# A change to a kernel

A Trainium2 kernel in raw Bass. Each change is traced through the code before it is run; then its result is given, and at the end why.

## The inputs

From the reference program:

~~~python
kernel_name = 'mk_cond_seq_d2_seqx_r4_29cc88'
~~~

The reference program's inputs, by name, type and shape:

~~~text
x: float32 [2, 1024, 288]
cond_1152: float32 [2, 288]
L0_cond_P: float32 [288, 64]
L0_cond_W: float32 [2016, 288]
L0_cond_b: float32 [2016]
L1_cond_qkv_w: float32 [288, 864]
L1_cond_qkv_b: float32 [864]
L1_cond_proj_w: float32 [288, 288]
L1_cond_proj_b: float32 [288]
L1_cond_fc1_w: float32 [288, 1152]
L1_cond_fc1_b: float32 [1152]
L1_cond_fc2_w: float32 [1152, 288]
L1_cond_fc2_b: float32 [288]
L1_cond_ada_w: float32 [288, 1728]
L1_cond_ada_b: float32 [1728]
~~~

## The kernel

This version passes the check below. Parts that the changes do not touch are left out, as marked.

~~~python
from contextlib import ExitStack
import concourse.bass as bass
from concourse import mybir
F32 = mybir.dt.float32
F16 = mybir.dt.float16
ALU = mybir.AluOpType
ACT = mybir.ActivationFunctionType
AX = mybir.AxisListType
B, T, D = 2, 1024, 288
R = 64
H, DH = 16, 18
MLP = 4 * D
P = 128
NT = B * T // P
CH = 512
NCH = B * T // CH
TPC = CH // P
BLK = ((0, 128), (128, 128), (256, 32))
NF = MLP // P
NSKEW = R * (R - 1) // 2
WTILES = 16
WROWS = NSKEW // WTILES
SQUARINGS = 16
FINE = 64.0
EPS = 1e-6
def build(nc, x, c, pmat, wskew, bskew, qkv_w, qkv_b, proj_w, proj_b, fc1_w, fc1_b, fc2_w, fc2_b, ada_w, ada_b, out):
    with ExitStack() as ctx:
        def sb(name, shape, dt=F32):
            return ctx.enter_context(nc.sbuf_tensor(name, shape, dt))
        def sem(name):
            return ctx.enter_context(nc.semaphore(name))
        psum = ctx.enter_context(nc.psum_tensor("psum", [P, 8, 512], F32))
        bank = [psum[:, i, :] for i in range(8)]
        X = sb("X", [P, NT, D])
        big = sb("big", [P, 22528])
        WL = big[0:WROWS, 0:WTILES * D].rearrange("p (t n) -> p t n", t=WTILES)
        o = WTILES * D
        ZT = big[:, 0:T]
        ROT = big[:, T:T + D].bitcast(F16).rearrange("p (s n) -> p s n", s=2)
        ZS = big[:, 5472:5472 + T].bitcast(F16).rearrange("p (s n) -> p s n", s=2)
        AD = big[:, T + D:T + 3 * D].rearrange("p (g n) -> p g n", g=2)
        ADA = big[:, o:o + 18 * D].rearrange("p (b n) -> p b n", b=3)
# ... lines 43 to 46 left out
        SWP = big[:, o:o + 3 * D].rearrange("p (b n) -> p b n", b=3)
        o += 3 * D
        WPG = big[:, WTILES * D:(WTILES + 3) * D].rearrange("p (b n) -> p b n", b=3)
        GATE0 = big[:, 12288:12288 + B * D].rearrange("p (b n) -> p b n", b=B)
        JUNK = big[0:WROWS, o:o + 4 * D].rearrange("p (a n) -> p a n", a=4)
        o += 6 * D
        assert o <= 22528 - 3 * B * T
        XT = big[:, 22528 - 3 * B * T:22528].rearrange("p (b t) -> p b t", b=3)
        stage = sb("stage", [P, 18 * D])
        SWQ = stage[:, 0:9 * D].rearrange("p (b n) -> p b n", b=3)
        SW2 = stage[:, 9 * D:18 * D].rearrange("p (b n) -> p b n", b=NF)
        WQ = sb("WQ", [P, 5, 3 * D], F16)
        WP = sb("WP", [P, B, 5, D], F16)
        W1 = sb("W1", [P, 5, MLP], F16)
        W2 = sb("W2", [P, 2, NF, D], F16)
        GATE = sb("GATE", [P, B, D])
        MOD = sb("MOD", [P, 4, 3, B])
# ... lines 64 to 69 left out
        def part(rows, *dims):
            n = 1
            for d in dims:
                n *= d
            a = scratch[0:rows, used[0]:used[0] + n]
            used[0] += n
            if len(dims) == 2:
                a = a.rearrange("p (a b) -> p a b", a=dims[0])
            if len(dims) == 3:
                a = a.rearrange("p (a b c) -> p a b c", a=dims[0], b=dims[1])
            return a
        VR = part(WROWS, 2, B, WTILES)
        BR = part(WROWS, WTILES)
        ADAB = part(1, 6 * D)
# ... lines 84 to 86 left out
        TWO = part(R, R)
        II = part(P, P)
        PS = part(P, 3, R)
        PT2 = part(P, D)
        CT = part(P, 3, B)
        SC = part(P, 3, 3, B)
        GA = part(P, 2 * R + 2)
        RI = part(P, R + 2)
        SG = part(P, R)
        RHO = part(R, R)
        ROWS = part(P, 4, R + 1)
        CO = part(P, R + 2)
        DJ = part(R, R)
        dg = part(R, 8)
        V2 = part(P, R)
        UP = part(R, B, R)
        NEGI = part(P, R)
        XX = part(P, 2 * R)
        YY = part(P, 2, 2 * R)
# ... lines 106 to 109 left out
        GATEB = scratch[0:1, o:o + 2 * D].rearrange("p (g n) -> p g n", g=2)
        SC32 = scratch[:, o + 2 * D:o + 2 * D + 96].rearrange("p (b n) -> p b n", b=3)
        ST = sb("ST", [P, 2, 8, NT])
        MV = sb("MV", [P, 2, NT, 2])
        BN = sb("BN", [P, 2, 6])
        SELV = sb("SELV", [P, 2 * DH], F16)
        ident16 = sb("ident16", [P, P], F16)
        MX = sb("MX", [P, NCH, 64])
        MRT = sb("MRT", [64, NCH, P], F16)
        RD = sb("RD", [P, 2, 2, 16])
        o = 0
        DX = D + 64
        XN = scratch[:, o:o + 2 * TPC * DX].rearrange("p (a t n) -> p a t n", a=2, t=TPC)
        o += 2 * TPC * DX
        T32 = scratch[:, o:o + 2 * CH].rearrange("p (a n) -> p a n", a=2)
        VG = scratch[:, 0:4 * CH].rearrange("p (a c g d) -> p a c g d", a=2, c=2, g=16)
        o += 2 * CH
        OT = [scratch[:, o + a_ * 5 * CH // 2:o + a_ * 5 * CH // 2 + CH] for a_ in range(2)]
        HT = scratch[:, o:o + 5 * CH].bitcast(F16).rearrange("p (a s n) -> p a s n", a=2, s=5)
        o += 5 * CH
        HV = scratch[:, o:o + 8 * D].bitcast(F16).rearrange("p (a h c s d) -> p a h c s d", a=4, h=H, c=2, s=2)
        assert o + 8 * D <= 4 * 2112 + 2 * D
        HQ = stage[:, 0:4096].bitcast(F16).rearrange("p (a w h c) -> p a w h c", a=TPC, w=2, h=H)
        TOK = scratch[:, 9312:9320]
        QKT = [big[:, 14336:22528].bitcast(F16).rearrange("p (w c) -> p w c", w=2),
               big[:, 0:8192].bitcast(F16).rearrange("p (w c) -> p w c", w=2)]
        VT = big[:, 8192:12288].bitcast(F16)
        E = big[:, 12288:12288 + 4 * CH].rearrange("p (a c n) -> p a c n", a=2, c=2)
        AO = stage[:, 0:NT * D].rearrange("p (b a e c d) -> p b a e c d", b=B, a=8, e=2, c=8)
        GT = [big[:, 0:NF * CH].bitcast(F16).rearrange("p (s f n) -> p s f n", s=2, f=NF),
              big[:, NF * CH:2 * NF * CH].bitcast(F16).rearrange("p (s f n) -> p s f n", s=2, f=NF)]
        G32 = big[:, 2 * NF * CH:2 * NF * CH + 2 * CH].rearrange("p (a n) -> p a n", a=2)
        YT = big[:, 2 * (NF + 1) * CH:2 * (NF + 1) * CH + 6 * D].rearrange("p (a n) -> p a n", a=6)
        B2ALL = stage[:, NT * D:NT * D + D]
        GB2 = scratch[:, 8704:8704 + B * D].rearrange("p (b n) -> p b n", b=B)
        gd = nc.dram_tensor("gate_rows", [2, B, D], F32, kind="Internal").ap()
        vd = nc.dram_tensor("skew_entries", [B, NSKEW], F32, kind="Internal").ap()
        in_p, in_c, in_w, in_br, in_ada, in_adab = (sem(n) for n in ("in_p", "in_c", "in_w", "in_br", "in_ada", "in_adab"))
        in_b2, x_bias = sem("in_b2"), sem("x_bias")
        gate_out, in_gate = sem("gate_out"), sem("in_gate")
        in_wq, in_wp, in_w1, in_w2 = (sem(n) for n in ("in_wq", "in_wp", "in_w1", "in_w2"))
        in_x = [sem(f"in_x{i}") for i in range(NCH)]
        consts = sem("consts")
        dense = sem("dense")
        pool_step = sem("pool_step")
        ct_clear = sem("ct_clear")
        silu_e = sem("silu_e")
        silu = sem("silu")
        row_psum = sem("row_psum")
        v_sum, v_all, v_out_done, up_clear, up_in = sem("v_sum"), sem("v_all"), sem("v_out_done"), sem("up_clear"), sem("up_in")
        gram = sem("gram")
        state0 = sem("state0")
        piv_row, piv_inv, coef, new = sem("piv_row"), sem("piv_inv"), sem("coef"), sem("new")
        rho_ready, row_ready = sem("rho_ready"), sem("row_ready")
        a_row, a_sign, two_ready = sem("a_row"), sem("a_sign"), sem("two_ready")
        fill_ready, fill_done = sem("fill_ready"), sem("fill_done")
        skew_psum, skew_ready = sem("skew_psum"), sem("skew_ready")
        exp_psum, exp_sb = sem("exp_psum"), sem("exp_sb")
        diag, root, basis = sem("diag"), sem("root"), sem("basis")
        rot_psum, rot_sb, z_split = sem("rot_psum"), sem("rot_sb"), sem("z_split")
        delta_ready, x_rot = sem("delta_ready"), sem("x_rot")
        weights = sem("weights")
        folded = sem("folded")
        mod_part = sem("mod_part")
        bn_s, stats, root2, scales = sem("bn_s"), sem("stats"), sem("root2"), sem("scales")
        ht_ones = sem("ht_ones")
        xn_ready, tr_ready, t32_ready, cast_done, split_done = (
            sem(n) for n in ("xn_ready", "tr_ready", "t32_ready", "cast_done", "split_done"))
        qk_ready, qk_high, qk_low = sem("qk_ready"), sem("qk_high"), sem("qk_low")
        att_const = sem("att_const")
        col_ready, col_done, dve_col_done = sem("col_ready"), sem("col_done"), sem("dve_col_done")
        vcol_ready, vcol_done = sem("vcol_ready"), sem("vcol_done")
        mr_psum, mr_ready = sem("mr_psum"), sem("mr_ready")
        max_in = [sem(f"max_in{i}") for i in range(NCH)]
        mx_ready, mx_used = sem("mx_ready"), sem("mx_used")
        s_ready, exp_done = sem("s_ready"), sem("exp_done")
        vg_psum, vg_ready, pv_ready, o_sum, o_norm = (sem(n) for n in ("vg_psum", "vg_ready", "pv_ready", "o_sum", "o_norm"))
        proj_ready, proj_mul, x_mid = sem("proj_ready"), sem("proj_mul"), sem("x_mid")
        fc1_ready, gelu_sb, g_high, g_low = sem("fc1_ready"), sem("gelu_sb"), sem("g_high"), sem("g_low")
        fc2_ready, y_mul, y_ready = sem("fc2_ready"), sem("y_mul"), sem("y_ready")
        y_out = [sem(f"y_out{i}") for i in range(6)]
        xn_main = sem("xn_main")
        vg_clear, ot_ready, o_turned = sem("vg_clear"), sem("ot_ready"), sem("o_turned")
        PIV = [bank[0], bank[1]]
        SPREAD = [bank[2], bank[5]]
        FILL = [bank[3], bank[4]]
        EXPM = bank[6]
        MISC = bank[7]
        TWOP, BELOW, IIP, ROTP = MISC[R:P, 0:R], MISC[:, 2 * R:3 * R + 2], bank[2][:, 0:2 * R], bank[5]
        UPPER, LOWER = slice(0, R), slice(R, P)
        XB = [bank[2], bank[3], bank[7], bank[4]]
        BRP = SPREAD[1][0:WROWS, D:D + WTILES]
        work = ["P'", (0, 0), (0, 1), (0, 2), (2, 0), (2, 1), (2, 2), (1, 0), (1, 1), (1, 2), (3, 0), (3, 1), (3, 2),
                "ada 0", "ada 1", (0, 3), (1, 3), "mod"]
        A_STEP = {"P'": 3, "ada 0": 1, "mod": 2, "ada 1": 1}
        ZT_AT = 34
        ADA_ROWS = ((0, 1, 3, 4), (2, 5))
        FG = len(work) - 1
        ADA1 = work.index("ada 1")
        XDONE = [work.index((i + 2, 2)) + 1 for i in range(2)]
        pieces = []
        for n, w in enumerate(work):
            pieces += [(n, p_) for p_ in range({"P'": 6, "mod": 3}.get(w, 4 if w[0] == "a" else 6 if w[1] == 3 else 4))]
        last_piece = {n: i for i, (n, _) in enumerate(pieces)}
        ROWS_AT = 4
        PRELUDE, KEEP, SHORT, THIN = 2, 320, 192, 96
        LAG = 2
        EXP_AT = 44
        piece_at, k, short, thin = [], 7, set(range(ROWS_AT, ROWS_AT + 3)), set()
        for n, w in enumerate(work):
            zt = w in ((0, 3), (1, 3))
            each = 1 if zt else A_STEP.get(w, 4)
            if zt:
                k = max(k, ZT_AT)
            mine = [k + i // each for i in range(sum(1 for m, _ in pieces if m == n))]
            (thin if zt else short).update(mine)
            piece_at += mine
            k = mine[-1] + 1
        def skew_now(k):
            n = B * (k - 7) if k < 12 else 5 + k - 7
            return range(n, min(n + (2 if k < 12 else 1), B * WTILES)) if k >= 7 else range(0)
        V_END = 33
        NEXP = 3 + SQUARINGS
        LAST = max(piece_at[-1] + 3, EXP_AT + NEXP + 3, R + 1)
        assert sum(len(skew_now(k)) for k in range(V_END + 1)) == B * WTILES
        assert all(piece_at[last_piece[work.index((i, 3))]] >= V_END for i in range(2))
        TURN1_AT = {2 * NCH: (3, 5, 7), 2 * NCH + 1: (5, 7, 8), 2 * NCH + 2: (3, 5, 7)}
        TURN_AT = ((5, 6, 7), (2, 4, 6), (2, 4, 6), ())
        DELTA_AT = ((4, 5, 6, 7), (1, 3, 5, 7))
        FC2_AT = (2, 4, 6, 8)
        def modulated(n):
            return n if n < NCH else n - NCH
        TRB = [bank[0], bank[1]]
        TR3 = [bank[0], bank[1], bank[4]]
        TR0 = [bank[0], bank[1], bank[7]]
        QB = [bank[7], bank[5], bank[6]]
        MXB, VB, PO = [bank[3], bank[4]], [bank[2], bank[7]], [bank[5], bank[6]]
        SB = [[bank[0], bank[1]], MXB]
        OB = VB
        FB = [bank[2], bank[3], bank[4]]
        YB = [bank[5], bank[6]]
        PARTS = ((0, 0, P), (1, 1, P), (2, 0, P), (3, 1, P), (0, 2, P), (1, 3, P), (4, 4, 98))
        TILES = (0, 2, 1, 3)
        NQ = 3 * TPC
        UB, CB = [bank[2], bank[5]], [bank[6], bank[7]]
        UNITS = 16 * B
        HALF = P // 2
        QSCALE = 8.0
        RANGE = 16.0
        MROW = 16.0
        MASK = (240.0, -60000.0)
        HALVES = 3 * DH
        MROWS = HALVES + 8
        jobs, slots = [], {}
        for pr in range(2 * NCH):
            for k in range(12 if pr < NCH else 8):
                slots.setdefault(6 * pr + 7 + k // 2, []).append(len(jobs))
                jobs.append((pr, k // 4, k % 4))
            for n in (0, 1):
                if pr == (4, 6)[n]:
                    slots.setdefault((36, 48)[n], []).append(len(jobs))
                    jobs.append(("max", n))
        JOB = {j: i for i, j in enumerate(jobs)}
        BY_DVE = [j[0] == 2 * NCH - 1 and i % 2 == 1 for i, j in enumerate(jobs)]
        NDVE = sum(BY_DVE)
        def copied(i):
            return (dve_col_done if BY_DVE[i] else col_done), sum(v == BY_DVE[i] for v in BY_DVE[:i + 1])
        AHEAD = {24 + 3 * s_: s_ for s_ in range(8)}
        LATER = {st: 1 for st in range(8)}
        ROWS_LATER, ROWS_BANK = {4: 2, 8: 3}, {4: VB[0], 8: MXB[0]}
        PAIRED = 10
        DVE_AT = 9
        FILL_AT = {1: CB[1], 2: CB[1], 49: UB[1], 50: UB[1], 51: UB[1], 52: UB[1]}
        EXP_TABLE_AT = 3 * NQ - 1
        NSLOT = 6 * 2 * NCH + 7 + 4
        assert max(slots) < NSLOT
        def unit(gu):
            n, i = divmod(gu, NQ)
            return n, i // 3, TILES[i // 3], i % 3
        def later(st):
            return [8 + sum(LATER.get(i, 0) for i in range(st)) + k for k in range(LATER.get(st, 0))]
        NORMS = [(0, TPC * n, TPC) for n in range(NCH)] + [(1, 0, TPC), (1, TPC, TPC), (1, 8, 8)]
        def operand(s_, c_, w, g, rows):
            b, u = divmod(s_, 16)
            return QKT[b][R * c_:R * c_ + rows, w, P * (4 * u + g):P * (4 * u + g + 1)]
        def small(s_, c_, w, g, e):
            b, u = divmod(s_, 8)
            at = P * (8 * u + g) + HALF * e
            return QKT[b][R * c_:R * c_ + MROWS, w, at:at + HALF]
        def columns(dst, first, q):
            return dst[:, P * first:P * (first + 16)].rearrange("p (v h m) -> p h v m", v=32, h=H)[:, 4 * q:4 * q + 4]
        block = ctx.enter_context(nc.Block())
        @block.sync
        def _(sp):
            for b, (r0, n) in enumerate(BLK):
                sp.dma_start(PS[0:n, b, :], pmat[r0:r0 + n, :]).then_inc(in_p, 16)
            sp.wait_ge(ct_clear, 1)
            for b, (r0, n) in enumerate(BLK):
                sp.dma_start(CT[0:n, b, :], c[:, r0:r0 + n].rearrange("b p -> p b"), allow_slow_non_contiguous=True).then_inc(in_c, 16)
            sp.dma_start(BR, bskew.rearrange("(p t) -> p t", p=WROWS)).then_inc(in_br, 16)
            sp.dma_start(WL, wskew.rearrange("(p t) n -> p t n", p=WROWS)).then_inc(in_w, 16)
            for i in (0, 2, 1, 3):
                b, a = divmod(TPC * i, 8)
                sp.dma_start(X[:, TPC * i:TPC * i + TPC, :], x[b].rearrange("(p a) d -> p a d", a=8)[:, a:a + TPC, :]).then_inc(in_x[i], 16)
            def staged(w, bias, dst, s_):
                sp.dma_start(dst[:, 0:2, :], w[0:2 * P, :].rearrange("(b p) n -> p b n", p=P)).then_inc(s_, 16)
                for g in range(3):
                    sp.dma_start(dst[32 * g:32 * g + 32, 2, :], w[2 * P:D, :]).then_inc(s_, 16)
                for g in range(2):
                    sp.dma_start(dst[96 + g:97 + g, 2, :], bias.rearrange("(a n) -> a n", a=1)).then_inc(s_, 16)
            staged(qkv_w, qkv_b, SWQ, in_wq)
            sp.dma_start(ADAB[:, :], ada_b.rearrange("(a n) -> a n", a=1)).then_inc(in_adab, 16)
            sp.dma_start(GATEB[:, :, :], ada_b.rearrange("(a g v n) -> a g v n", a=1, g=2, v=3)[:, :, 2, :]).then_inc(in_adab, 16)
            for b, (r0, n) in enumerate(BLK):
                sp.dma_start(ADA[0:n, b, :], ada_w[r0:r0 + n, :]).then_inc(in_ada, 16)
            staged(proj_w, proj_b, SWP, in_wp)
            staged(fc1_w, fc1_b, SW1, in_w1)
            sp.dma_start(SW2, fc2_w.rearrange("(b p) n -> p b n", p=P)).then_inc(in_w2, 16)
            sp.wait_ge(v_all, 1)
            sp.dma_start(vd.rearrange("b (p t) -> p b t", p=WROWS), VR[:, 1]).then_inc(v_out_done, 16)
            sp.wait_ge(v_out_done, 16)
            sp.wait_ge(up_clear, 1)
            for i in range(0, R - 1, 2):
                at, rows = i * (2 * R - 1 - i) // 2, min(2, R - 1 - i)
                src = bass.AP(tensor=vd.tensor, offset=vd.offset + at, ap=[[R - 2 - i, rows], [NSKEW, B], [1, R - 1 - i]])
                sp.dma_start(UP[i:i + rows, :, i + 1:R], src, allow_slow_non_contiguous=True).then_inc(up_in, 16)
            sp.wait_ge(weights, 5)
            src = bass.AP(tensor=fc2_b.tensor, offset=fc2_b.offset, ap=[[0, P], [1, D]])
            sp.dma_start(B2ALL, src).then_inc(in_b2, 16)
            sp.wait_ge(fill_done, ADA1 + 1)
            for g in range(2):
                sp.dma_start(gd[g], AD[32 * g:32 * g + B, 1, :]).then_inc(gate_out, 16)
            sp.wait_ge(gate_out, 32)
            for g, dst in ((0, GATE0), (1, GATE)):
                src = bass.AP(tensor=gd.tensor, offset=gd.offset + g * B * D, ap=[[0, P], [1, B * D]])
                sp.dma_start(dst.rearrange("p b n -> p (b n)"), src).then_inc(in_gate, 16)
            def max_row(n):
                if n < 2:
                    sp.wait_ge(*copied(JOB[("max", n)]))
                else:
                    sp.wait_ge(mr_ready, n - 1)
                for c_ in range(2):
                    at = 32 * P * (n % 2)
                    row = QKT[n // 2][R * c_ + MROWS:R * c_ + MROWS + 1, 0, at:at + 32 * P]
                    sp.dma_start(row.rearrange("p (u j) -> p u j", u=32), MRT[32 * c_:32 * c_ + 32, n, :]).then_inc(max_in[n], 16)
            for n in range(NCH):
                max_row(n)
            for t in range(NT):
                sp.wait_ge(y_ready, t + 1)
                sp.dma_start(out[t // 8].rearrange("(p a) d -> p a d", a=8)[:, t % 8, :], YT[:, t % 6, :]).then_inc(y_out[t % 6], 16)
            for j in range(6):
                sp.wait_ge(y_out[j], 16 * len(range(j, NT, 6)))
        @block.gpsimd
        def _(pool):
            steps = [0]
            def chain(ins):
                steps[0] += 1
                ins.then_inc(pool_step, 1)
                pool.wait_ge(pool_step, steps[0])
            pool.memset(CT[:, :, :], 0.0).then_inc(ct_clear, 1)
            chain(pool.memset(ident[:, :], 0.0))
            chain(pool.memset(below[:, :], -1.0))
            chain(pool.memset(GA[LOWER, :], 0.0))
            chain(pool.affine_select(out=ident[:, :], in_=ident[:, :], compare_op=ALU.not_equal, fill=1.0, base=0,
                                     pattern=[[-1, P]], channel_multiplier=1))
            for g in range(2):
                half = below[R * g:R * g + R, :]
                chain(pool.affine_select(out=half, in_=half, compare_op=ALU.is_gt, fill=0.0, base=LAG * g,
                                         pattern=[[-1, R + 2]], channel_multiplier=1))
            chain(pool.memset(SC32[:, :, :], 0.0))
            chain(pool.memset(ones[:, :], 1.0))
            chain(pool.tensor_scalar(TWO, ident[0:R, 0:R], 2.0, None, ALU.mult))
            pool.tensor_copy(GA[UPPER, R:2 * R], ident[0:R, 0:R]).then_inc(consts, 1)
            pool.wait_ge(consts, 1)
            for g in range(2):
                at = slice(R * g, R * g + R)
                chain(pool.tensor_scalar(NEGI[at, :], ident[at, at], -1.0, None, ALU.mult))
            pool.memset(UP[:, :, :], 0.0).then_inc(up_clear, 1)
            for g in range(2):
                for h in range(2):
                    chain(pool.tensor_copy(II[R * g:R * g + R, R * h:R * h + R], ident[R * g:R * g + R, R * g:R * g + R]))
            chain(pool.tensor_copy(order.rearrange("p (v m) -> p v m", v=16), ident.rearrange("p (m v) -> p v m", m=8)))
            for e in range(2):
                chain(pool.tensor_copy(pairs.rearrange("p (h e m) -> p e h m", h=H, e=2)[:, e],
                                       ident[:, P // 2 * e:P // 2 * e + P // 2].rearrange("p (h m) -> p h m", h=H)))
            pool.memset(MOD[:, :, :, :], 0.0).then_inc(consts, 1)
            pool.wait_ge(consts, 2)
            chain(pool.memset(lowrow[:, :], 0.0))
            chain(pool.memset(lowrow[64:P, :], -1.0))
            chain(pool.affine_select(out=lowrow[96:P, :], in_=lowrow[96:P, :], compare_op=ALU.not_equal, fill=0.0, base=0,
                                     pattern=[[0, 1]], channel_multiplier=1))
            for c_ in range(2):
                at = 2 * DH * c_
                chain(pool.tensor_tensor(SELV[:, DH * c_:DH * c_ + DH], ident[:, at:at + DH], ident[:, at + DH:at + 2 * DH], ALU.add))
            for src, dst, n, s_ in ((SWQ, WQ, 3 * D, in_wq), (SW1, W1, MLP, in_w1)):
                pool.wait_ge(s_, 96)
                chain(pool.tensor_scalar(src[:, 0:2, :], src[:, 0:2, :], FINE, None, ALU.mult))
                chain(pool.tensor_copy(dst[:, 0:2, :], src[:, 0:2, :]))
                pool.tensor_tensor(dst[:, 2:4, :], src[:, 0:2, :], dst[:, 0:2, :], ALU.subtract).then_inc(weights, 1)
                r = slice(0, 98)
                chain(pool.tensor_scalar(src[r, 2, :], src[r, 2, :], FINE, None, ALU.mult))
                chain(pool.tensor_copy(dst[r, 4, :], src[r, 2, :]))
                chain(pool.tensor_scalar(dst[r, 4, :], dst[r, 4, :], lowrow[r, :], None, ALU.mult))
                pool.tensor_tensor(dst[r, 4, :], src[r, 2, :], dst[r, 4, :], ALU.add).then_inc(weights, 1)
            pool.wait_ge(in_w2, 16)
            chain(pool.tensor_scalar(SW2, SW2, FINE, None, ALU.mult))
            chain(pool.tensor_copy(W2[:, 0], SW2))
            pool.tensor_tensor(W2[:, 1], SW2, W2[:, 0], ALU.subtract).then_inc(weights, 1)
            chain(pool.tensor_copy(TOK, ident[:, 0:8]))
            for j in range(1, 16):
                chain(pool.tensor_tensor(TOK, TOK, ident[:, 8 * j:8 * j + 8], ALU.add))
            for i in range(TPC):
                hot = TOK.unsqueeze(1).broadcast_to([P, H, 8])
                chain(pool.tensor_scalar(HQ[:, i, 0, :, HALVES:MROWS], hot, MASK[0], None, ALU.mult))
                chain(pool.tensor_scalar(HQ[:, i, 1, :, HALVES:MROWS], hot, -MASK[1], MASK[1], ALU.mult, ALU.add))
                chain(pool.memset(HQ[:, i, 0, :, MROWS:R], 0.0))
# ... lines 426 to 467 left out
        def _(pe):
            def clock(out, left, cols):
                pe.matmul(out[:, 0:cols], left, left[:, 0:1].broadcast_to([P, cols]), start=True, stop=True)
# ... lines 471 to 525 left out
            def skew_matrix():
                pe.wait_ge(consts, 2)
                pe.wait_ge(up_in, 16 * (R // 2))
                pe.matmul(IIP, ident[:, :], II[:, :], start=True, stop=True)
                for b in range(B):
                    o_ = EXPM[R * b:R * b + R, 0:R]
                    pe.matmul(o_, ident[0:R, 0:R], UP[:, b, :], start=True, stop=False)
                    mm = pe.matmul(o_, UP[:, b, :], NEGI[UPPER, :], start=False, stop=True)
                mm.then_inc(skew_psum, 1)
            def exp_step(n):
                if n == 0:
                    pe.wait_ge(skew_ready, 2)
                pe.wait_ge(exp_sb, n + 1)
                src = YY[:, n % 2, :]
                for h in range(2):
                    cols = slice(R * h, R * h + R)
                    for b in range(B):
                        g = slice(R * b, R * b + R)
                        lhs = (XX if n < 3 else src)[g, R - R * h:2 * R - R * h]
                        mm = pe.matmul(EXPM[g, cols], lhs, src[g, cols], start=True, stop=True)
                mm.then_inc(exp_psum, 1)
# ... lines 547 to 591 left out
            def kept(t):
                if t == 1:
                    pe.wait_ge(fill_done, FG + 1)
                pe.matmul(XB[t][:, 0:D], ident[:, :], X[:, t, :], start=True, stop=False)
# ... lines 596 to 628 left out
                for z, r in ((0, 0), (1, 0), (0, 1))[parts]:
                    if t == 0 and r:
                        pe.wait_ge(rot_sb, 4)
                    mm = pe.matmul(out[:, 0:D], ZS[g, z, P * a:P * a + P], ROT[g, r, :], start=t >= TPC and z + r == 0, stop=r == 1)
                    if r:
                        mm.then_inc(delta_ready, 1)
            def turn(n, blocks=(0, 1, 2)):
                attended = NCH <= n < 2 * NCH
                if attended:
                    pe.wait_ge(o_norm, 8 * ((n - NCH) // 2 + 1))
                for b in blocks:
                    r0, k = BLK[b]
                    idx = 3 * n + b
                    f = TR3[b] if attended else TR0[b] if n == 0 else TRB[idx % 2]
                    if NCH < n < 2 * NCH or idx in (6 * NCH, 6 * NCH + 1):
                        pe.wait_ge(split_done, idx - 2)
                    elif idx > 2 and n != NCH:
                        pe.wait_ge(cast_done, idx - 1)
                    for j in range(TPC):
                        cols = slice(P * j, P * j + P)
                        rows = 96 if b == 2 else P
                        if b == 0 and not attended:
                            pe.wait_ge(xn_main, TPC * modulated(n) + j + 1)
                        if b == 2 and not attended:
                            pe.wait_ge(xn_ready, modulated(n) + 1)
                        if n < NCH:
                            mm = pe.transpose(f[0:rows, cols], XN[:, n % 2, j, r0:r0 + rows], order[:, :])
                            continue
                        if not attended:
                            mm = pe.transpose(f[0:rows, cols], XN[:, n % 2, j, r0:r0 + rows], ident[:, :])
                            continue
                        at = D * (TPC * (n - NCH) + j) + r0
                        if b < 2:
                            mm = pe.transpose(f[:, cols], stage[:, at:at + P], pairs[:, :])
                        else:
                            for g in range(3):
                                mm = pe.matmul(f[32 * g:32 * g + 32, cols], stage[:, at:at + 32], pairs[:, :], start=True, stop=True)
                    mm.then_inc(tr_ready, 1)
            def maxima(s_):
                if s_ % 2 == 0:
                    for q in (2, 3):
                        pe.wait_ge(*copied(JOB[(s_ // 2, 1, q)]))
                if s_ == 0:
                    pe.wait_ge(x_rot, NT)
                else:
                    pe.wait_ge(mx_used, s_)
                for g in range(8):
                    for e in range(2):
                        for c_ in range(2):
                            mm = pe.matmul(MXB[c_][HALF * e:HALF * e + HALF, HALF * g:HALF * g + HALF], small(s_, c_, 0, g, e),
                                           small(s_, c_, 1, g, e), start=True, stop=True)
                mm.then_inc(mx_ready, 1)
            def max_turn(out, n):
                pe.wait_ge(mx_used, 4 * (n + 1))
                return pe.transpose(out[0:64, 0:P], MX[:, n, :], ident[:, :])
            def v_columns(out, pr, q):
                for hh in range(4):
                    mm = pe.matmul(out[0:4 * DH, P * hh:P * hh + P],
                                   HV[:, 2 * (pr // 2 % 2) + pr % 2, 4 * q + hh].rearrange("p c s d -> p (c s d)"), ident16[:, :],
                                   start=True, stop=True)
                return mm
            def job(i):
                if i == 0:
                    pe.wait_ge(att_const, 1)
                if i >= 2:
                    pe.wait_ge(*copied(i - 2))
                out = CB[i % 2]
                if jobs[i][0] == "max":
                    max_turn(out, jobs[i][1]).then_inc(col_ready, 1)
                    return
                pr, w, q = jobs[i]
                pe.wait_ge(qk_low, 6 * pr + 3 + w + 1)
                if w == 2:
                    mm = v_columns(out, pr, q)
                else:
                    for hh in range(4):
                        for c_ in range(2):
                            mm = pe.matmul(out[R * c_:R * c_ + R, P * hh:P * hh + P], HQ[:, 2 * (pr % 2) + c_, w, 4 * q + hh, :],
                                           ident16[:, :], start=True, stop=True)
                mm.then_inc(col_ready, 1)
            def qkv(gu):
                n, i, a, w = unit(gu)
                if gu % NQ == 0:
                    pe.wait_ge(split_done, 3 * n + 2)
                    if n == 0:
                        pe.wait_ge(weights, 2)
                        pe.wait_ge(ht_ones, 2)
                if gu >= 2:
                    pe.wait_ge(qk_low, gu - 1)
                for p_, (a_, w_, r) in enumerate(PARTS):
                    if gu % NQ == 0 and p_ == 6:
                        pe.wait_ge(split_done, 3 * n + 3)
                    mm = pe.matmul(UB[gu % 2][:, 0:D], HT[0:r, n % 2, a_, P * a:P * a + P], WQ[0:r, w_, D * w:D * w + D],
                                   start=(p_ == 0), stop=(p_ == 6))
                mm.then_inc(qk_ready, 1)
            for t, parts in ((0, slice(0, 2)), (1, slice(0, 2)), (0, slice(2, 3)), (1, slice(2, 3)), (2, slice(0, 3)), (3, slice(0, 3))):
                delta(t, parts)
            for _ in range(3):
                clock(PIV[1], ident[:, :], 2 * P)
            for t in range(TPC, TPC + 2):
                delta(t)
                clock(PIV[1], ident[:, :], 2 * P)
            turn(0)
            for t in range(TPC + 2, 2 * TPC):
                delta(t)
                clock(CB[0], ident[:, :], 2 * P)
            for gu in range(NSLOT):
                n, m = divmod(gu, NQ)
                if n < NCH:
                    if m in TURN_AT[n]:
                        turn(n + 1, (TURN_AT[n].index(m),))
                    qkv(gu)
                for i in slots.get(gu, ()):
                    job(i)
                if gu in FILL_AT:
                    if gu == NQ * NCH + 1:
                        pe.wait_ge(qk_low, NQ * NCH)
                    clock(FILL_AT[gu], ident[:, :], P)
                if gu in AHEAD:
                    maxima(AHEAD[gu])
                if n + 2 < NCH and m in DELTA_AT[n]:
                    delta(TPC * (n + 2) + DELTA_AT[n].index(m))
            def scores(s_):
                if s_ % 8 == 0:
                    pe.wait_ge(max_in[s_ // 8], 32)
                if 1 <= s_ <= PAIRED:
                    pe.wait_ge(exp_done, s_)
                if s_ > PAIRED:
                    pe.wait_ge(exp_done, s_ - 1)
                    pe.wait_ge(mr_ready, 2)
                for g in range(4):
                    for c_ in range(2):
                        mm = pe.matmul(SB[s_ % 2 if s_ > PAIRED else 0][c_][:, P * g:P * g + P], operand(s_, c_, 1, g, MROWS + 1),
                                       operand(s_, c_, 0, g, MROWS + 1), start=True, stop=True)
                mm.then_inc(s_ready, 1)
            def v_late(w, q):
                pe.wait_ge(vg_ready, w)
                if q >= 2:
                    pe.wait_ge(vcol_done, 4 * (w - 4) + q - 1)
                v_columns(VB[q % 2], w, q).then_inc(vcol_ready, 1)
            def v_groups(w):
                if w < 4:
                    pe.wait_ge(*copied(JOB[(w, 2, 3)]))
                else:
                    pe.wait_ge(vcol_done, 4 * (w - 4) + 4)
                if w >= 2:
                    pe.wait_ge(o_norm, 2 * (w - 1))
                for g in range(16):
                    at, to = P * (16 * (w % 4) + g), 2 * DH * (g % 8)
                    mm = pe.matmul(VB[g // 8][:, to:to + 2 * DH], VT[0:4 * DH, at:at + P], SELV[0:4 * DH, :], start=True, stop=True)
                mm.then_inc(vg_psum, 1)
            def values(s_):
                w, q = divmod(s_, 4)
                pe.wait_ge(exp_done, s_ + 1)
                if q == 0:
                    pe.wait_ge(vg_ready, w + 1)
                for c_ in range(2):
                    if q == 0 and w:
                        pe.wait_ge(ot_ready, 2 * w + c_ - 1)
                    for g in range(4):
                        mm = pe.matmul(PO[c_][32 * g:32 * g + 32, P * q:P * q + P], VG[:, w % 2, c_, 4 * q + g, :],
                                       E[:, s_ % 2, c_, P * g:P * g + P], start=True, stop=True)
                mm.then_inc(pv_ready, 1)
            def turn_values(w):
                pe.wait_ge(vg_ready, min(w + 2, UNITS // 4))
                if w == 0:
                    pe.wait_ge(mr_ready, 1)
                if w:
                    pe.wait_ge(o_norm, 2 * w)
                if 4 <= w + 2 < UNITS // 4:
                    pe.wait_ge(vcol_done, 4 * (w - 2) + 4)
                for c_ in range(2):
                    pe.wait_ge(ot_ready, 2 * w + c_ + 1)
                    for q in range(4):
                        mm = pe.transpose(OB[c_][:, P * q:P * q + P], OT[c_][:, P * q:P * q + P], ident[:, :])
                    mm.then_inc(o_turned, 1)
            pe.wait_ge(cast_done, 3 * NCH)
            pe.wait_ge(*copied(JOB[(NCH - 1, 2, 3)]))
            scores(0)
            pe.wait_ge(col_done, len(jobs) - NDVE)
            pe.wait_ge(dve_col_done, NDVE)
            v_groups(0)
            for st in range(UNITS + 3):
                if 1 <= st < UNITS:
                    scores(st)
                for s_ in later(st):
                    maxima(s_)
                if 1 <= st <= UNITS:
                    values(st - 1)
                if st in ROWS_LATER:
                    pe.wait_ge(vg_ready, st // 4 + 1)
                    max_turn(ROWS_BANK[st], ROWS_LATER[st]).then_inc(mr_psum, 1)
                if st % 4 < 2 and 4 <= st // 4 + 1 < UNITS // 4:
                    for q in range(2 * (st % 4), 2 * (st % 4) + 2):
                        v_late(st // 4 + 1, q)
                if st >= 4 and st % 4 == 2:
                    turn_values(st // 4 - 1)
                if st % 4 == 3 and st // 4 + 1 < UNITS // 4:
                    v_groups(st // 4 + 1)
            def project(n):
                pe.wait_ge(split_done, 3 * n + 2)
                if n == NCH:
                    pe.wait_ge(folded, 2 * B)
                for j in range(TPC):
                    t = TPC * (n - NCH) + j
                    if t >= 3:
                        pe.wait_ge(proj_mul, t - 2)
                    for p_, (a_, w_, r) in enumerate(PARTS):
                        if j == 0 and p_ == 6:
                            pe.wait_ge(split_done, 3 * n + 3)
                        mm = pe.matmul(QB[t % 3][:, 0:D], HT[0:r, n % 2, a_, P * j:P * j + P], WP[0:r, t // 8, w_, :], start=(p_ == 0), stop=(p_ == 6))
                    mm.then_inc(proj_ready, 1)
            turn(NCH)
            for n in range(NCH, 2 * NCH):
                turn(n + 1)
                project(n)
            def fc1(n):
                pe.wait_ge(split_done, 3 * n + 2)
                if n == 2 * NCH:
                    pe.wait_ge(weights, 4)
                for m in range(NF):
                    if m in TURN1_AT.get(n, ()):
                        turn(n + 1, (TURN1_AT[n].index(m),))
                    idx = NF * (n - 2 * NCH) + m
                    if idx >= 3:
                        pe.wait_ge(gelu_sb, idx - 2)
                    if n > 2 * NCH and m in FC2_AT:
                        fc2(n - 1, FC2_AT.index(m))
                    for p_, (a_, w_, r) in enumerate(PARTS):
                        if m == 0 and p_ == 6:
                            pe.wait_ge(split_done, 3 * n + 3)
                        mm = pe.matmul(FB[idx % 3], W1[0:r, w_, P * m:P * m + P], HT[0:r, n % 2, a_, :], start=(p_ == 0), stop=(p_ == 6))
                    mm.then_inc(fc1_ready, 1)
            def fc2(n, j):
                c_ = n - 2 * NCH
                if c_ == 0:
                    pe.wait_ge(weights, 5)
                g = GT[c_ % 2]
                t = TPC * c_ + j
                if t >= 2:
                    pe.wait_ge(y_mul, t - 1)
                cols = slice(P * j, P * j + P)
                for f in range(NF):
                    if j == 0:
                        pe.wait_ge(g_low, NF * c_ + f + 1)
                    for a_, w_ in ((0, 0), (1, 0), (0, 1)):
                        mm = pe.matmul(YB[t % 2][:, 0:D], g[:, a_, f, cols], W2[:, w_, f, :], start=(f == 0 and a_ + w_ == 0), stop=(f == NF - 1 and w_ == 1))
                mm.then_inc(fc2_ready, 1)
            for n in range(2 * NCH, 3 * NCH):
                fc1(n)
            for j in range(TPC):
                fc2(3 * NCH - 1, j)
        @block.scalar
        def _(act):
            act.wait_ge(in_c, 48)
            act.activation(SC[:, 0], CT[:, :, :], ACT.Exp, scale=-1.0).then_inc(silu_e, 1)
            def fill_out(n):
                act.wait_ge(fill_ready, n + 1)
                f = FILL[n % 2]
                if work[n] == "P'":
                    cp = act.copy(PT2[:, :], f[:, 0:D])
                elif work[n] == "mod":
                    act.wait_ge(consts, 2)
                    fv = f[:, 0:3 * P].rearrange("p (m v b) -> p v m b", m=3, v=4)[:, :, :, 0:B]
                    for q in range(2):
                        cp = act.activation(MOD[:, q:4:2, 0:2, :], fv[:, q:4:2, 0:2, :], ACT.Copy, scale=FINE, bias=FINE * q)
                        for rep in range(3):
                            cp = act.activation(MOD[32 * rep:32 * rep + 32, q:4:2, 2, :], fv[0:32, q:4:2, 2, :], ACT.Copy, scale=FINE, bias=FINE * q)
                            if rep < 2 or q == 0:
                                cp.then_inc(mod_part, 1)
                elif work[n][0] == "a":
                    g = int(work[n][-1])
                    rows = 32 * len(ADA_ROWS[g])
                    if g:
                        act.mul(AD[0:32, 1, :], f[0:32, 0:D], FINE).then_inc(mod_part, 1)
                        cp = act.mul(AD[32:64, 1, :], f[32:64, 0:D], 1.0 / (FINE * FINE))
                    else:
                        cp = act.copy(AD[0:rows, g, :], f[0:rows, 0:D])
                else:
                    i, b = work[n]
                    if b < 3:
                        k = BLK[b][1]
                        cp = act.copy(XT[0:k, b, CH * i:CH * i + CH], f[0:k, :])
                    else:
                        act.wait_ge(v_all, 1)
                        cp = act.mul(ZT[:, CH * i:CH * i + CH], f[:, :], 1.0 / RANGE)
                cp.then_inc(fill_done, 1)
            for k in range(LAST + 1):
                if k < R - 1:
                    act.wait_ge(piv_inv, k + 1)
                    act.activation(RHO[:, k:k + 1], RI[UPPER, k:k + 1], ACT.Sqrt, scale=1.0).then_inc(rho_ready, 1)
# ... lines 920 to 933 left out
            def norm_root(q):
                l, t0, k = NORMS[q]
                act.wait_ge(stats, q + 1)
                act.activation(ST[:, l, 1, t0:t0 + k], ST[:, l, 0, t0:t0 + k], ACT.Sqrt).then_inc(root2, 1)
# ... lines 938 to 1011 left out
            def exponentials(s_):
                act.wait_ge(s_ready, s_ + 1)
                if s_ >= 2:
                    act.wait_ge(pv_ready, s_ - 1)
                act.activation(E[:, s_ % 2, :, :], psum[:, 3:5, :] if s_ > PAIRED and s_ % 2 else psum[:, 0:2, :], ACT.Exp, scale=DH ** -0.5 / (QSCALE * QSCALE)).then_inc(exp_done, 1)
            def v_out(w):
                act.wait_ge(vg_psum, w + 1)
                if w == 0:
                    act.wait_ge(vg_clear, 2)
                if w >= 2:
                    act.wait_ge(pv_ready, 4 * w - 4)
                for v in range(2):
                    cp = act.mul(VG[:, w % 2, :, 8 * v:8 * v + 8, 0:DH],
                                 VB[v][:, 0:16 * DH].rearrange("p (g c d) -> p c g d", g=8, c=2), 1.0 / QSCALE)
                cp.then_inc(vg_ready, 1)
            def values_out(w):
                act.wait_ge(pv_ready, 4 * w + 4)
                if w >= 1:
                    act.wait_ge(o_turned, 2 * w)
                for c_ in range(2):
                    act.copy(OT[c_], PO[c_]).then_inc(ot_ready, 1)
            for st in range(UNITS + 1):
                if st < UNITS:
                    exponentials(st)
                if st == 0:
                    v_out(0)
                if st in ROWS_LATER:
                    act.wait_ge(mr_psum, ROWS_LATER[st] - 1)
                    act.mul(MRT[:, ROWS_LATER[st], :], ROWS_BANK[st][0:64, 0:P], 1.0 / MROW).then_inc(mr_ready, 1)
                if st < DVE_AT:
                    if st >= 4 and st % 4 == 0:
# ... lines 1043 to 1045 left out
            def product_out(t):
                act.wait_ge(proj_ready, t + 1)
                if t >= 6:
                    act.wait_ge(x_mid, t - 5)
                act.mul(YT[:, t % 6, :], QB[t % 3][:, 0:D], 1.0 / (FINE * FINE)).then_inc(proj_mul, 1)
# ... lines 1051 to 1062 left out
            def gelu(n):
                for m in range(NF):
                    if m in TURN1_AT.get(n, ()):
                        turn_out(n + 1, 1, (TURN1_AT[n].index(m),))
                    if n == 2 * NCH + 1 and m == 2:
                        norm_root(NCH + 2)
                    idx = NF * (n - 2 * NCH) + m
                    act.wait_ge(fc1_ready, idx + 1)
                    if idx >= 2:
                        act.wait_ge(g_low, idx - 1)
                    act.activation(G32[:, idx % 2, :], FB[idx % 3], ACT.Gelu, scale=1.0 / (FINE * FINE)).then_inc(gelu_sb, 1)
# ... lines 1074 to 1076 left out
        def _(dve):
# ... lines 1078 to 1083 left out
            def silu_cond():
                dve.wait_ge(silu_e, 1)
                dve.tensor_scalar(SC[:, 1], SC[:, 0], 1.0, None, ALU.add).then_inc(silu_e, 1)
                dve.wait_ge(silu_e, 2)
                dve.reciprocal(SC[:, 2], SC[:, 1]).then_inc(silu_e, 1)
                dve.wait_ge(silu_e, 3)
                dve.tensor_tensor(SC32[:, :, 0:B], SC[:, 2], CT[:, :, :], ALU.mult).then_inc(silu, 1)
            def skew_entries(k):
                for n in skew_now(k):
                    if n == 0:
                        dve.wait_ge(in_w, 16)
                        dve.wait_ge(row_psum, 2)
                    if n >= 4:
                        dve.wait_ge(v_sum, n - 3)
                    t, b = divmod(n, B)
                    dve.tensor_tensor_reduce(JUNK[:, n % 4, :], WL[:, t, :], SPREAD[b][0:WROWS, 0:D], 1.0, 0.0, ALU.mult, ALU.add,
                                             VR[:, 0, b, t:t + 1]).then_inc(v_sum, 1)
            def sign(j):
                dve.scalar_tensor_tensor(out=SG[LOWER, j:j + 1], in0=GA[LOWER, j + LAG:j + LAG + 1], scalar=0.0, in1=TWOP[:, j:j + 1],
                                         op0=ALU.is_ge, op1=ALU.mult).then_inc(a_sign, 1)
# ... lines 1104 to 1171 left out
            def stat(l, t):
                idx = NT * l + t
                if t >= 2 or l:
                    dve.wait_ge(bn_s, 2 * idx - 2)
                dve.bn_stats(BN[:, t % 2, :], XB[t][:, 0:D] if t < TPC and l == 0 else X[:, t, :]).then_inc(bn_s, 1)
                dve.wait_ge(bn_s, 2 * idx + 1)
                dve.bn_aggr(MV[:, l, t, :], BN[:, t % 2, :]).then_inc(bn_s, 1)
            def norm_var(q):
                l, t0, k = NORMS[q]
                dve.wait_ge(bn_s, 2 * (NT * l + t0 + k))
                dve.tensor_scalar(ST[:, l, 0, t0:t0 + k], MV[:, l, t0:t0 + k, 1], EPS, None, ALU.add).then_inc(stats, 1)
# ... lines 1183 to 1197 left out
            def source(n, l, tiles=range(TPC)):
                if 2 <= n < NCH or n >= 2 * NCH + 2:
                    dve.wait_ge(tr_ready, 3 * n - 3)
                for j in tiles:
                    t = TPC * (n % NCH) + j
                    dve.tensor_scalar(XN[:, n % 2, j, 0:D], X[:, t, :], MV[:, l, t, 0:1], ST[:, l, 6, t:t + 1],
                                      ALU.subtract, ALU.mult).then_inc(xn_main, 1)
                if tiles[-1] < TPC - 1:
                    return
                dve.wait_ge(xn_main, TPC * (modulated(n) + 1))
                dve.tensor_copy(XN[:, n % 2, :, D:DX].rearrange("p t (a c) -> p t a c", a=2),
                                XN[:, n % 2, :, D - 32:D].unsqueeze(2).broadcast_to([P, TPC, 2, 32])).then_inc(xn_ready, 1)
# ... lines 1210 to 1222 left out
            def maximum(s_):
                dve.wait_ge(mx_ready, s_ + 1)
                n, u = divmod(s_, 4)
                dve.tensor_reduce(MX[:, n, :].rearrange("p (c g) -> p c g", c=2)[:, :, 8 * u:8 * u + 8],
                                  psum[:, 3:5, :].rearrange("p a (g c) -> p a g c", g=8), AX.X, ALU.max,
                                  negate=True).then_inc(mx_used, 1)
            def rotated(t, measured=True):
                dve.wait_ge(delta_ready, t + 1)
                dve.tensor_tensor(X[:, t, :], FILL[t % 2][:, 0:D], X[:, t, :], ALU.add).then_inc(x_rot, 1)
                if not measured:
                    return
                dve.wait_ge(x_rot, t)
                if t % TPC:
                    stat(0, t - 1)
                if t % TPC == TPC - 1:
                    dve.wait_ge(x_rot, t + 1)
                    stat(0, t)
# ... lines 1240 to 1254 left out
            def low(gu):
                n, i, a, w = unit(gu)
                dve.wait_ge(qk_high, gu + 1)
                src = UB[gu % 2][:, 0:D].rearrange("p (h d) -> p h d", h=H)
                if w == 2:
                    hi, lo = HV[:, 2 * (n % 2) + i // 2, :, i % 2, 0, :], HV[:, 2 * (n % 2) + i // 2, :, i % 2, 1, :]
                else:
                    hi = HQ[:, i, w, :, 0:DH]
                    lo = HQ[:, i, w, :, 2 * DH:3 * DH] if w else HQ[:, i, w, :, DH:2 * DH]
                dve.scalar_tensor_tensor(out=lo, in0=src, scalar=QSCALE / (FINE * FINE), in1=hi,
                                         op0=ALU.mult, op1=ALU.subtract).then_inc(qk_low, 1)
            def job_out(i):
                pr, w, q = jobs[i]
                dve.wait_ge(col_ready, i + 1)
                dve.tensor_copy(columns(QKT[pr // 4][:, w, :], 16 * (pr % 4), q),
                                CB[i % 2].rearrange("p (h v m) -> p h v m", h=4, v=32)).then_inc(dve_col_done, 1)
# ... lines 1271 to 1316 left out
            def values_out(w):
                dve.wait_ge(pv_ready, 4 * w + 4)
                dve.wait_ge(o_turned, 2 * w)
                for c_ in range(2):
                    dve.tensor_copy(OT[c_], PO[c_]).then_inc(ot_ready, 1)
            def v_late_out(w, q):
                dve.wait_ge(vcol_ready, 4 * (w - 4) + q + 1)
                dve.tensor_copy(columns(VT, 16 * (w - 4), q)[0:4 * DH],
                                VB[q % 2][0:4 * DH, :].rearrange("p (h v m) -> p h v m", h=4, v=32)).then_inc(vcol_done, 1)
            for st in range(UNITS + 3):
                for s_ in later(st):
# ... lines 1328 to 1336 left out
            def middle(t0, k):
                for t in range(t0, t0 + k):
                    dve.wait_ge(x_mid, t + 1)
                    stat(1, t)
# ... lines 1341 to 1383 left out
            def result(n, j):
                t = TPC * (n - 2 * NCH) + j
                dve.wait_ge(fc2_ready, t + 1)
                if t == 0:
                    dve.wait_ge(in_gate, 32)
                if t >= 6:
                    dve.wait_ge(y_out[t % 6], 16 * (t // 6))
                dve.tensor_tensor(YT[:, t % 6, :], YB[t % 2][:, 0:D], GATE[:, t // 8, :], ALU.mult).then_inc(y_mul, 1)
                dve.wait_ge(y_mul, t + 1)
                dve.wait_ge(x_bias, t + 1)
                dve.tensor_tensor(YT[:, t % 6, :], YT[:, t % 6, :], X[:, t, :], ALU.add).then_inc(y_ready, 1)
# ... lines 1395 to 1400 left out
_INS = ["x", "cond_1152", "L0_cond_P", "L0_cond_W", "L0_cond_b", "L1_cond_qkv_w", "L1_cond_qkv_b", "L1_cond_proj_w",
        "L1_cond_proj_b", "L1_cond_fc1_w", "L1_cond_fc1_b", "L1_cond_fc2_w", "L1_cond_fc2_b", "L1_cond_ada_w", "L1_cond_ada_b"]
def kernel(**inputs):
# ... lines 1404 to 1409 left out
    for name in _INS:
        a = _np.ascontiguousarray(inputs[name])
        arrays[f"in_{name}_dram"] = a
        args.append(nc.dram_tensor(f"in_{name}_dram", a.shape, _mybir.dt.from_np(a.dtype), kind="ExternalInput").ap())
    args.append(nc.dram_tensor("out_0_dram", (2, 1024, 288), _mybir.dt.float32, kind="ExternalOutput").ap())
# ... lines 1415 to 1418 left out
~~~

## The check

Each version is built for the chip and then run in the instruction-level simulator with its race detector on. The run must end, and the outputs must be finite and agree with the reference within bounds. A version can fail by a data race, a semaphore race, a deadlock, NaN or inf, wrong values, a read of memory that it has not written, or a refusal by the build. The simulator fills memory that was never written with NaN and refuses most reads of bytes that still belong to an earlier tile. The race detector takes semaphore waits and drains, with what follows from them, as order. Queue order serves between TensorE's matmuls and transposes, except in the row-tile case below; on another engine it does not order a compute instruction's write after an earlier compute instruction's read, whatever the distance. It also counts as data races, when nothing orders them, two engines on one PSUM bank and 32-partition quadrant, reads included; two matmuls from different row tiles of one tiling mode into one bank and quadrant; and two Pool instructions in which different Q7 cores both read or both write the same 16 partitions, the cores being counted from each operand's start partition. A wait on an engine's compute instruction covers its earlier compute instructions. Most reads of SBUF or PSUM bytes last written under another tensor's name are refused, padding included.

## Change 1, to the kernel above

~~~diff
--- before.py
+++ after.py
@@ -275,9 +275,9 @@
         def copied(i):
             return (dve_col_done if BY_DVE[i] else col_done), sum(v == BY_DVE[i] for v in BY_DVE[:i + 1])
         AHEAD = {24 + 3 * s_: s_ for s_ in range(8)}
-        LATER = {st: 1 for st in range(8)}
-        ROWS_LATER, ROWS_BANK = {4: 2, 8: 3}, {4: VB[0], 8: MXB[0]}
-        PAIRED = 10
+        LATER = {st: 2 for st in range(4)}
+        ROWS_LATER, ROWS_BANK = {2: 2, 4: 3}, {2: VB[0], 4: MXB[0]}
+        PAIRED = 6
         DVE_AT = 9
         FILL_AT = {1: CB[1], 2: CB[1], 49: UB[1], 50: UB[1], 51: UB[1], 52: UB[1]}
         EXP_TABLE_AT = 3 * NQ - 1
@@ -771,6 +771,8 @@
                     pe.wait_ge(*copied(JOB[(w, 2, 3)]))
                 else:
                     pe.wait_ge(vcol_done, 4 * (w - 4) + 4)
+                if w == 1:
+                    pe.wait_ge(mr_ready, 1)
                 if w >= 2:
                     pe.wait_ge(o_norm, 2 * (w - 1))
                 for g in range(16):
~~~

### Trace

1. The diff in order.
- `LATER` becomes `{0..3: 2}`: late maxima 8..15, banks 3 and 4, semaphores `mx_ready` and `mx_used`, buffer `MX`.
- `ROWS_LATER` becomes `{2: 2, 4: 3}` and `ROWS_BANK` becomes `{2: VB[0], 4: MXB[0]}`: row turns into banks 2 and 3, `mr_psum`, `mr_ready`, `MRT`.
- `PAIRED` goes from 10 to 6: scores alternate between banks 0/1 and 3/4 earlier.
- `v_groups(1)` gains `pe.wait_ge(mr_ready, 1)`.

2. `later(st)` is `8 + sum(previous) + k`. It gives st 0: 8, 9; st 1: 10, 11; st 2: 12, 13; st 3: 14, 15; st 4 onward: empty. That is eight units, each once and in order, matching `mx_used` counts 9..16. `small(15, ...)` has b=1, u=7, g up to 7, so its columns end at 8192, inside QKT[1].

3. Can two maxima in one step collide in banks 3 and 4? `maxima(9)` waits `mx_used` 9, which DVE's `maximum(8)` increments after its read. `maxima(13)` waits 13 and `maxima(15)` waits 15. Every pair has this handshake, so the banks are never written under a read.

4. Can the handshake block? DVE runs `for s_ in later(st)` at the head of each step. PE at st 0 needs DVE st 0, and PE at st 3 needs `maximum(14)` from DVE st 3. DVE's work between those points is partly in lines 1328-1336, left out. Printed DVE helpers of this loop, `values_out` and `v_late_out`, wait for `pv_ready` of whole groups or for `vcol_ready`, which start at group 0's last value and at st 12. No printed wait closes a cycle.

5. Row turn 2 at st 2. PE waits `vg_ready` 2//4+1 = 1, then `max_turn` waits `mx_used` 12. Units 8..11 were issued at st 0 and 1, so 12 is reached. Bank 2 last held `v_groups(0)`; ACT's `v_out(0)` at st 0 reads it and raises `vg_ready` to 1. The write into bank 2 is therefore after that read.

6. Does `v_groups(1)` at st 3 overwrite bank 2 before ACT has copied the row? ACT at st 2 waits `mr_psum` 1, reads bank 2 and raises `mr_ready` to 1. The added wait asks exactly this. ACT reaches it after `exponentials(2)`, needing `pv_ready` 1 from PE st 1. The old schedule had the turn after `v_groups(1)`, so this wait is the new protection needed, and it suffices.

7. Row turn 3 at st 4. PE waits `vg_ready` 2, then `mx_used` 16. Could ACT sit in `mr_psum` 2 before it issues `v_out(1)`? The call of `v_out(1)` is in lines 1043-1045, left out. Before the change, PE at st 4 also waited `vg_ready` 2 before raising `mr_psum` to 1, while ACT at st 4 waited `mr_psum` 1 ahead of those left-out lines. `v_out(1)` must then precede ACT's st 4 row wait. ACT's new wait at st 2 needs PE st 2, which asks for `vg_ready` 1 and not 2, so that wait does not depend on `v_out(1)`. No cycle appears.

8. Bank 3 for that turn: `mx_used` 16 means DVE has read banks 3 and 4 for unit 15. ACT copies the row and raises `mr_ready` to 2.

9. `PAIRED = 6`. `scores(6)` uses banks 0/1 after `exp_done` 6. `scores(7)` waits `exp_done` 6 and `mr_ready` 2, then writes banks 3/4, whose last readers were ACT's row copy and DVE's unit 15; both are covered. `scores(8)` waits `exp_done` 7, so unit 6 has been read from 0/1. `scores(9)` waits 8, covering unit 7. `scores(31)` waits 30, covering unit 29. ACT selects `psum[:, 3:5, :]` with the same `s_ > PAIRED and s_ % 2`. E is still guarded by `pv_ready` s-1.

10. SP `max_row(2)` and `max_row(3)` wait `mr_ready` 1 and 2, in the order ACT raises them. The rows go to QKT[1] partitions 62 and 126. Maxima 14 and 15 may still be reading, but `small` takes `MROWS` = 62 rows, partitions 0..61 and 64..125. Disjoint. Earlier column copies into partitions 62 and 126 are ordered: PE waited for all jobs before the loop, and the row chain follows PE. Scores 16 and 24 wait `max_in` 32.

11. `turn_values(0)` at st 6 writes banks 2/7 after `vg_ready` 2, `mr_ready` 1 and `ot_ready`; still sound. `v_late` starts at st 12, and no other printed PE instruction in the loop touches banks 3/4.

12. The riskiest new access is the bank 2 row at st 2 against `v_groups(1)`, closed by `pe.wait_ge(mr_ready, 1)`. The earlier alternation is closed by `pe.wait_ge(mr_ready, 2)` and `exp_done`. What remains is DVE's left-out work in steps 0..3. The forecast is a pass.

Verdict before the run: it passes the check (chance of passing: 88 in 100).

### Result

The version passed the check.

## Why change 1 passed

A near version failed with a data race:

~~~text
PsumBankConflict: PSUM bank conflict (core 0): PE WRITE(psum) and the earlier Activation READ(psum) both use PSUM bank 2, partitions 0-31, and nothing orders them: the earlier instruction is Activation instruction #322 and engine PE is only synchronized with Activation instructions through #321.
Prior Instruction I-5986 : ACT Activation wait:S[mr_psum]>=1 out=[dt.float16@MRT_set+256:[[512, 64], [1, 128]]] in=[dt.float32@psum_set+1024:[[4096, 64], [1, 128]], 0, 0.0625, 0] func=ActivationFunctionType.Identity  update:S[mr_ready]++1
[cut]
~~~

From that version to this one:

~~~diff
--- before.py
+++ after.py
@@ -772,4 +772,6 @@
                 else:
                     pe.wait_ge(vcol_done, 4 * (w - 4) + 4)
+                if w == 1:
+                    pe.wait_ge(mr_ready, 1)
                 if w >= 2:
                     pe.wait_ge(o_norm, 2 * (w - 1))
~~~

The risky place is bank 2 (`VB[0]`) at steps 2 and 3. `ROWS_LATER` now starts with `{2: 2}`, so PE turns row 2 into bank 2 at step 2 and raises `mr_psum` to 1. ACT copies it out with `act.mul(MRT[:, 2, :]...)`, raising `mr_ready` to 1. At step 3 `v_groups(1)` writes bank 2 again. Its printed waits on ACT before that reach only `exp_done` 3, and `exponentials(2)` is issued just before the row copy. The added `pe.wait_ge(mr_ready, 1)` covers the copy.

The near version lacks only that wait. Its message names an Activation read at `psum_set+1024` (1024/512 = bank 2) with `wait:S[mr_psum]>=1`, and PE synchronized only through #321, one short of #322. #321 is likely `exponentials(2)`. The PE writer is not named; likely it is `v_groups(1)`.

In the starting kernel the turn came at step 4, after `v_groups(1)`, and the next bank 2 write, `turn_values(0)`, waits for `mr_ready` 1. The deciding rule, two engines on one bank and quadrant need an order, reads included, is in the message and in the Trainium skill's page on PSUM. Banks 3 and 4 stay guarded by `mx_used`, `mr_ready` 2 and `exp_done` s-1.

The trace in hindsight. The forecast was right. Step 6 decided it: it asked whether `v_groups(1)` overwrites bank 2 before ACT's copy and closed it with the added wait, which the near run confirms. The recounts hold: units 8 to 15 over steps 0 to 3, `mx_used` 12 and 16, `scores(7)` waiting for `exp_done` 6 and `mr_ready` 2, and `v_late` starting at step 12. Steps 4 and 7 rested partly on left-out lines, DVE's step body and the place of `v_out(1)`; step 7 inferred that place from the old schedule's waits. The pass settles both doubts about a cycle in the simulator; a chip run is not run.

To carry over. When a PSUM turn is moved ahead of another write to the same bank, check that the later PE write is ordered after the copy that empties the bank, for instance by a wait for the semaphore raised by that copy, since a wait on the engine's previous instruction stops one short.
